# A change to a kernel

A Trainium2 kernel in raw Bass. Each change is traced through the code before it is run; then its result is given, and at the end why.

## The inputs

The reference program's inputs, by name, type and shape:

~~~text
L0_attn_a_x: float32 [1, 2048, 128]
L0_attn_a_w_qkv: float32 [384, 128]
L0_attn_a_w_out: float32 [128, 128]
L0_attn_b_ln_scale: float32 [128]
L0_attn_b_ln_bias: float32 [128]
L0_attn_b_Wq: float32 [128, 1024]
L0_attn_b_Wkv: float32 [128, 512]
L0_attn_b_qn_scale: float32 [64]
L0_attn_b_qn_bias: float32 [64]
L0_attn_b_kn_scale: float32 [64]
L0_attn_b_kn_bias: float32 [64]
L0_attn_b_Wout: float32 [1024, 128]
L0_ffn_Wqkv: float32 [6, 128, 3072]
L0_ffn_q_scale: float32 [6, 64]
L0_ffn_k_scale: float32 [6, 64]
L0_ffn_Wo: float32 [6, 1024, 128]
L0_ffn_ln_g: float32 [6, 128]
L0_ffn_ln_b: float32 [6, 128]
L0_ffn_W1: float32 [6, 128, 682]
L0_ffn_b1: float32 [6, 682]
L0_ffn_W2: float32 [6, 341, 128]
L0_ffn_b2: float32 [6, 128]
~~~

## The kernel

This version passes the check below. Parts that the changes do not touch are left out, as marked.

~~~python
from contextlib import ExitStack
import numpy as np
import concourse.bass as bass
from concourse import mybir
F32 = mybir.dt.float32
F32R = mybir.dt.float32r
BF16 = mybir.dt.bfloat16
ALU = mybir.AluOpType
ACT = mybir.ActivationFunctionType
AX = mybir.AxisListType
S = 2048
D = 128
NCH = S // 128
NB = S // 512
# ... lines 15 to 17 left out
INNER = H * DH
# ... lines 19 to 21 left out
START = 1
NEG = -1.0e30
def shape_constants():
# ... lines 25 to 39 left out
    t = np.arange(S, dtype=f)
# ... lines 41 to 44 left out
    power = (np.arange(S) % 128) / (WIN // 2)
    scale = base[None, :] ** power[:, None]
    sign = np.where(np.arange(DH) < DH // 2, -1.0, 1.0)
    def chunked(a):
        return a.reshape(NCH, 128, DH).transpose(1, 0, 2).reshape(128, NCH * DH).astype(f)
# ... lines 50 to 57 left out
    cols = [hi_q * 1.0 - lo_q, lo_q * 1.0, hi_k * 1.0 - lo_k, lo_k * 1.0,
            ((r == 24) | (r == 25)) * 1.0,
            np.where(i < 64, 1.0, -1.0), np.where(i < 64, 0.0, 1.0)]
    parts["rows"] = np.stack(cols, 1).astype(f)
    parts["sum_rows"] = ((i[:, None] // 32 == i[None, :] // 32) & (i[:, None] % 32 == 8)).astype(f)
    at, place = 0, {}
# ... lines 64 to 66 left out
    return np.concatenate(list(parts.values()), 1), place
def build(nc, A, out, place, stages=("A", "S0", "B", "S1")):
    n_const = A["shape_constants"].shape[1]
    ctx = ExitStack()
    with ctx:
        def sem(name):
            return ctx.enter_context(nc.semaphore(name))
        def sb(name, shape, dt=F32, at=ctx):
            return at.enter_context(nc.sbuf_tensor(name, shape, dt))
# ... lines 76 to 86 left out
        XM = sb("XM", [128, S])
        XA = sb("XA", [128, S + 1])
        XB = sb("XB", [128, S + 1])
        centred = sb("centred", [128, S])
        normed = sb("normed", [128, S])
        squares = sb("squares", [128, 2, 512])
        variance = sb("variance", [128, NCH])
        rstd = sb("rstd", [128, NCH])
# ... lines 95 to 101 stand in the diff
        wout_nat = sb("wout_nat", [128, D], F32, mem)
        wq_rows = sb("wq_rows", [128, 16, 32], F32, mem)
        wk_rows = sb("wk_rows", [128, 16, 32], F32, mem)
# ... lines 105 to 113 left out
        QT = sb("QT", [128, S], F32R, mem)
        KT = sb("KT", [128, S], F32R, mem)
        V4 = sb("V4", [128, NCH, 4, 32], F32, mem)
# ... lines 117 to 124 left out
        out_nat = sb("out_nat", [128, NCH, D], F32, mem)
        mem.close()
        mem = ExitStack()
# ... lines 128 to 133 left out
        b_wo = sb("b_wo", [128, D], F32, mem)
        z2 = XA[:, 1:S + 1]
        b_sum = XB[:, 1:S + 1].rearrange("p (i c) -> p i c", i=2)
        mean2 = sb("mean2", [128, 2], F32, mem)
        b_variance = sb("b_variance", [128, 8 * NB], F32, mem)
        b_rstd = sb("b_rstd", [128, 8 * NB], F32, mem)
        QA = [[sb(f"QA{i}{h}", [128, S], F32R, mem) for h in range(2)] for i in range(2)]
        QB = [[sb(f"QB{i}{h}", [66, S], F32R, mem) for h in range(2)] for i in range(2)]
# ... lines 142 to 148 stand in the diff
        b_hi = sb("b_hi", [32, 128], F32R, mem)
        b_lo = sb("b_lo", [32, 128], F32R, mem)
        Pb = sb("Pb", [128, B_RING, 1024], F32, mem)
        Oc = sb("Oc", [128, 512], F32, mem)
        b_inv = sb("b_inv", [128, 512], F32, mem)
        Ob = sb("Ob", [128, 512], F32, mem)
        mem.close()
        mem = ExitStack()
# ... lines 157 to 165 left out
        rot = [sb(f"rot{i}", [128, NCH * DH], F32, mem) for i in range(4)]
# ... lines 167 to 191 left out
        names = ("consts_in x_in wa_in setup_pool setup_dve setup_act xm_done "
                 "ln_mean ln_centred ln_square ln_var ln_eps ln_pow ln_diag ln_bc ln_half ln_done "
# ... lines 194 to 197 left out
                 "rq_done rk_done qn_done kn_done max_done sub_done pt_mm pt_sb sum_done inv_done on_done xb_done "
                 "w1_mm gelu_done hid_done w2_mm f_done stack_in stack_out "
                 "tr_x tr_wo wa_rows a_w a_qk a_round a_scaled a_split a_v a_vsb a_s1 a_max a_comb a_neg a_nt "
# ... lines 201 to 207 stand in the diff
        LN_S1 = LN_B + 2 + 4 * 3
        block = ctx.enter_context(nc.Block())
        def pe_mean(pe, o, src):
# ... lines 211 to 225 left out
        def pool_rstd(pool, m, b):
            pool.wait_ge(s["ln_eps"], START + m + 1)
            pool.tensor_tensor(rstd[:, 4 * b:4 * b + 4], variance[:, 4 * b:4 * b + 4], minus_half[:, 0:4], ALU.pow)\
                .then_inc(s["ln_pow"], 1)
        def dve_centre(dve, o, m, b, src):
            dve.wait_ge(s["ln_mean"], START + m + 1)
            dve.tensor_tensor(centred[:, b * 512:b * 512 + 512], src, o[:, 0:512], ALU.subtract)\
               .then_inc(s["ln_centred"], 1)
        def dve_eps(dve, o, m, b, eps):
            dve.wait_ge(s["ln_var"], START + m + 1)
            dve.tensor_scalar(variance[:, 4 * b:4 * b + 4], o[:, 512:516], eps, None, ALU.add)\
               .then_inc(s["ln_eps"], 1)
        def dve_diag(dve, m, b):
            dve.wait_ge(s["ln_pow"], START + m + 1)
# ... lines 240 to 275 left out
        def dve_affine(dve, idx, dst, g, bias):
            def finish(b, c, r):
                cols = slice(b * 512, b * 512 + 512)
                dve.tensor_tensor(dst[:, cols], c, r, ALU.mult).then_inc(s["ln_half"], 1)
                dve.wait_ge(s["ln_half"], START + idx * NB + b + 1)
                dve.tensor_scalar(dst[:, cols], dst[:, cols], g, bias, ALU.mult, ALU.add)\
                   .then_inc(s["ln_done"], 1)
            return finish
        def dve_plain(dve, idx, dst):
            def finish(b, c, r):
                dve.tensor_tensor(dst[:, b * 512:b * 512 + 512], c, r, ALU.mult).then_inc(s["ln_half"], 1)
                dve.wait_ge(s["ln_half"], START + idx * NB + b + 1)
                dve.sem_inc(s["ln_done"], 1)
            return finish
        LAST = NCH + 2
        def steps(eng, lam, step, start=0, end=LAST):
            def one(c, at=None):
                static = isinstance(c, int)
                at = c if static else at
                step(lam * NCH + c, c, at % 2, at < NCH, 1 <= at <= NCH, 2 <= at <= NCH + 1, at >= 3)
# ... lines 296 to 306 left out
        def back_to(g, c, k):
            return g - min(c, k) if isinstance(c, int) else g - k
# ... lines 309 to 314 left out
        def sp_stack(sp, call):
# ... lines 316 to 321 left out
            def layer(L, following):
# ... lines 323 to 334 left out
                sp.wait_ge(s["y_mm"], START + lam * NCH)
# ... lines 336 to 349 left out
                def window_values(g, c, par, front, mid, late, back):
# ... lines 351 to 353 left out
                    sp.sem_inc(s["passed"], 1)
                    sp.wait_ge(s["pv_mm"], START + back_to(g, c, 1))
                    for x in range(2):
                        cols = slice(512 * x, 512 * x + 512)
# ... lines 358 to 371 left out
        def pe_stack(pe, call):
            n0 = LN_S0 if call == 0 else LN_S1
            with pe.Fori(0, DEPTH) as L:
                lam = L + DEPTH * call
                pe.wait_ge(s["w_lo_done"], START + first_third(call) + 3 * (L + 1))
                def project_in(o, par, third):
                    for i in range(2):
                        cols = slice(third * INNER + i * 512, third * INNER + (i + 1) * 512)
# ... lines 380 to 384 left out
                def step(g, c, par, front, mid, late, back):
                    if front:
                        pe.wait_ge(s["xc_done"], START + g + 1)
                        pe.wait_ge(s["q_evac"], START + g)
                        pe.wait_ge(s["kT_sb"], START + back_to(g, c, 1))
                        project_in(slot[0], par, 0).then_inc(s["q_mm"], 1)
                    if mid:
                        pe.wait_ge(s["qn_done"], START + g)
                        pe.wait_ge(s["xb_done"], START + 2 * back_to(g, c, 3))
# ... lines 394 to 397 left out
                    if front:
                        pe.wait_ge(s["v_sb"], START + g)
                        project_in(slot[3], par, 1).then_inc(s["k_mm"], 1)
# ... lines 401 to 424 left out
                    if late:
                        pe.wait_ge(s["pt_sb"], START + g - 1)
                        pe.wait_ge(s["vs_in"], START + VS * (g - 1))
                        pe.sem_inc(s["passed"], 1)
# ... lines 429 to 437 left out
                    if front:
                        pe.wait_ge(s["k_evac"], START + g + 1)
                        project_in(slot[3], par, 2).then_inc(s["v_mm"], 1)
# ... lines 441 to 466 left out
                def mean(b):
                    if b == 0:
                        pe.wait_ge(s["kT_sb"], START + (lam + 1) * NCH)
                    pe.wait_ge(s["xb_done"], START + 2 * (lam * NCH) + 8 * (b + 1))
# ... lines 471 to 484 left out
                for b in range(NB):
# ... lines 486 to 489 left out
                    for t, (j, a, m) in enumerate(tiles_of(b)):
                        if b == 0 and t == 0:
                            pe.wait_ge(s["xb_done"], START + 2 * (lam + 1) * NCH)
                            pe.wait_ge(s["on_done"], START + (lam + 1) * NCH)
                            pe.wait_ge(s["v_sb"], START + (lam + 1) * NCH)
# ... lines 495 to 512 left out
        def act_stack(act, call):
# ... lines 514 to 519 left out
            with act.Fori(0, DEPTH) as L:
                lam = L + DEPTH * call
                third = first_third(call) + 3 * (L + 1)
                def step(g, c, par, front, mid, late, back):
# ... lines 524 to 544 left out
                    if late:
                        act.wait_ge(s["pt_mm"], START + g - 1)
                        act.wait_ge(s["pv_mm"], START + back_to(g, c, 2))
# ... lines 548 to 560 left out
                    if back:
                        act.wait_ge(s["ot_mm"], START + g - 2)
                        act.wait_ge(s["y_mm"], START + back_to(g, c, 3))
# ... lines 564 to 572 left out
                steps(act, lam, step, 0, NCH)
                act_square(act, n, 0)
                act.wait_ge(s["v_mm"], START + (lam + 1) * NCH)
                round_third(third, 0)
                steps(act, lam, step, NCH + 1, NCH + 1)
                round_third(third + 1, 1)
                steps(act, lam, step, NCH + 2, LAST)
# ... lines 580 to 591 left out
        def pool_stack(pool, call):
            n0 = LN_S0 if call == 0 else LN_S1
            def rest_of_third(count, i):
                cols = slice(i * INNER, (i + 1) * INNER)
                pool.wait_ge(s["w_hi_done"], START + count + 1)
                pool.tensor_tensor(w_lo[:, cols], w_raw[:, :], w_hi[:, cols].bitcast(F32), ALU.subtract)\
# ... lines 598 to 600 left out
            with pool.Fori(0, DEPTH) as L:
# ... lines 602 to 617 left out
                def step(g, c, par, front, mid, late, back):
                    if front:
# ... lines 620 to 626 left out
                        pool.tensor_tensor(rot_out[0][:, :], rot_out[0][:, :], rot_sin[0], ALU.add)\
# ... lines 628 to 636 left out
        def dve_stack(dve, call):
            n0 = LN_S0 if call == 0 else LN_S1
            with dve.Fori(0, DEPTH) as L:
                lam = L + DEPTH * call
                def take_chunk(g, c, par, used):
                    dve.wait_ge(s["v_mm"], START + used)
                    x = XA[:, bass.ds(c * 128, 128)]
                    dve.tensor_copy(x_hi[par][:, :], x).then_inc(s["xh_done"], 1)
                    dve.wait_ge(s["xh_done"], START + g + 1)
                    dve.tensor_tensor(x_lo[par][:, :], x, x_hi[par][:, :].bitcast(F32), ALU.subtract)\
                       .then_inc(s["xc_done"], 1)
                dve.wait_ge(s["stack_in"], START + NB * (call + 1) * 2)
                dve.wait_ge(s["f_done"], START + 2 * NB * lam)
                take_chunk(lam * NCH, 0, 0, lam * NCH)
                take_chunk(lam * NCH + 1, 1, 1, lam * NCH)
                dve.wait_ge(s["scales_in"], START + (lam + 1) * 96)
                dve.wait_ge(s["bk_done"], START + lam * NCH)
                for i, name in enumerate(("rot_q_cos", "rot_q_sin", "rot_k_cos", "rot_k_sin")):
                    dve.tensor_tensor(rot[i][:, :].rearrange("p (c d) -> p c d", d=DH),
                                      const(name).rearrange("p (c d) -> p c d", d=DH),
                                      qk_scales[:, i:i + 1, :].to_broadcast([128, NCH, DH]), ALU.mult)\
# ... lines 658 to 666 left out
                def norm_squared(i, g, squared, summed, used, done):
                    dve.wait_ge(s[squared], START + g + 1)
                    dve.tensor_reduce(norm2[i][:, :], heads(sq[:, :]), AX.X, ALU.add).then_inc(s[summed], 1)
# ... lines 670 to 673 left out
                def normalise(i, g, summed, inverted, done):
                    dve.wait_ge(s[summed], START + g + 1)
                    dve.wait_ge(s[inverted], START + g + 1)
                    v = heads(rot_out[i][:, :])
                    dve.tensor_tensor(v, v, inv_norm[i][:, :].unsqueeze(2).to_broadcast([128, H, DH]), ALU.mult)\
# ... lines 679 to 686 stand in the diff
                                          AX.X, ALU.max).then_inc(s["max_done"], 1)
                        dve.wait_ge(s["max_done"], START + g - 1)
                        dve.wait_ge(s["pt_mm"], START + back_to(g, c, 2))
                        dve.tensor_tensor(probs[:, :].rearrange("p (j x k) -> p j x k", x=2, k=64), by_bank,
                                          row_max[:, :].rearrange("p (x j) -> p j x", x=2).unsqueeze(3)
                                          .to_broadcast([128, 8, 2, 64]), ALU.subtract).then_inc(s["sub_done"], 1)
                    if front:
                        cos_half(0, g, c, "q_copy", "tq_mm", "aq_done")
                        norm_squared(0, g, "q_evac", "cq_done", "iq_done", "nq_done")
                    if late:
                        dve.wait_ge(s["probs_exp"], START + g - 1)
                        dve.tensor_reduce(row_sum[:, :], heads(probs[:, :]), AX.X, ALU.add).then_inc(s["sum_done"], 1)
                        dve.wait_ge(s["sum_done"], START + g - 1)
                        dve.reciprocal(row_inv[:, :], row_sum[:, :]).then_inc(s["inv_done"], 1)
                    if front:
                        cos_half(1, g, c, "k_copy", "tk_mm", "ak_done")
                        norm_squared(1, g, "k_evac", "ck_done", "ik_done", "nk_done")
                    if late:
                        dve.wait_ge(s["pv_mm"], START + g - 1)
                        dve.wait_ge(s["inv_done"], START + g - 1)
                        dve.wait_ge(s["ot_mm"], START + back_to(g, c, 2))
# ... lines 708 to 710 left out
                    if front:
                        dve.wait_ge(s["ak_done"], START + g + 1)
                        dve.wait_ge(s["bk_done"], START + g + 1)
                        dve.tensor_tensor(rot_out[1][:, :], rot_out[1][:, :], rot_sin[1], ALU.add)\
# ... lines 715 to 720 stand in the diff
                        dve.wait_ge(s["y_mm"], START + g - 2)
                        t0 = (c - 3) * 128
                        for p, o in ((slice(0, 64), 0), (slice(64, 128), 1)):
                            dve.tensor_tensor(XB[p, bass.ds(t0 + o, 128)], XA[p, bass.ds(t0 + o, 128)],
                                              slot[1][p, 0:128], ALU.add).then_inc(s["xb_done"], 1)
                idx = n0 + 1 + L
                n = idx * NB
                finish = dve_affine(dve, idx, normed, ffn_cols[:, 0:1], ffn_cols[:, 1:2])
                def centre(b):
                    dve.wait_ge(s["xb_done"], START + 2 * (lam * NCH) + 8 * (b + 1))
                    dve_centre(dve, slot[0], n + b, b, XB[:, b * 512:b * 512 + 512])
                steps(dve, lam, step, 0, NCH)
                centre(0)
                steps(dve, lam, step, NCH + 1, NCH + 1)
                dve_eps(dve, slot[0], n, 0, 1e-5)
                steps(dve, lam, step, NCH + 2, NCH + 2)
# ... lines 737 to 739 left out
                for b in range(NB):
# ... lines 741 to 743 left out
                    for t, (j, a, m) in enumerate(tiles_of(b)):
# ... lines 745 to 748 left out
                        dve.scalar_tensor_tensor(out=hidden[0:m, j, :], in0=slot[j + 1][0:m, 0:512],
                                                 scalar=b1[0:m, 0, j:j + 1], in1=gate[0:m, j, :],
                                                 op0=ALU.add, op1=ALU.mult).then_inc(s["hid_done"], 1)
# ... lines 752 to 756 left out
                    for p, o in ((slice(0, 64), 0), (slice(64, 128), 1)):
                        cols = slice(b * 512 + o, b * 512 + o + 512)
                        dve.scalar_tensor_tensor(out=XA[p, cols], in0=slot[b % 3 + 1][p, 0:512], scalar=ffn_cols[p, 2:3],
                                                 in1=XB[p, cols], op0=ALU.add, op1=ALU.add).then_inc(s["f_done"], 1)
            dve.wait_ge(s["f_done"], START + 2 * NB * DEPTH * (call + 1))
            for b in range(NB):
                for p, o in ((slice(0, 64), 0), (slice(64, 128), 1)):
                    dve.tensor_tensor(XM[p, b * 512:b * 512 + 512], XM[p, b * 512:b * 512 + 512],
                                      XA[p, b * 512 + o:b * 512 + o + 512], ALU.add).then_inc(s["xm_done"], 1)
# ... lines 766 to 769 left out
        A_TILES = [(i, u) for i in range(NCH) for u in range(1 + (i >= 8))]
# ... lines 771 to 783 left out
        def pe_setup(pe):
            pe.wait_ge(s["consts_in"], START + 16)
            pe.wait_ge(s["x_in"], START + 16)
            for c in range(NCH):
# ... lines 788 to 798 left out
        def act_setup(act):
            act.wait_ge(s["tr_x"], START + 1)
            for i in range(2):
                act.activation(XM[:, i * 1024:(i + 1) * 1024], slot[i][:, :], ACT.Copy).then_inc(s["setup_act"], 1)
# ... lines 803 to 830 left out
        def sp_first(sp):
            with sp.Fori(0, 4) as g:
                sp.wait_ge(s["a_hi"], START + g + 1)
                sp.sem_inc(s["passed"], 1)
# ... lines 835 to 844 left out
        def pe_first(pe):
# ... lines 846 to 849 left out
            with pe.Fori(0, 4) as g:
# ... lines 851 to 887 left out
                def scores(n):
                    qb, k = units[n]
                    c0 = max(0, 128 * (k - 4 * qb))
                    for half in range(2):
                        h2 = 2 * n + half
                        if h2 >= 3:
                            pe.wait_ge(s["a_exp"], START + 2 * A_UNITS * g + h2 - 2)
                        for e in range(2):
                            hh = 2 * half + e
                            rows = slice(32 * hh, 32 * hh + A_PE_ROWS + 2)
                            diag = k >= 4 * qb
                            o = slot[h2 % 3]
                            mm = pe.matmul(o[:, 512 * e + c0:512 * e + 512], KT[rows, 128 * k:128 * k + 128],
                                           QT[rows, 512 * qb + c0:512 * qb + 512], start=True, stop=True)
                            if diag:
                                mm = pe.matmul(o[:, 512 * e + c0:512 * e + c0 + 128], ident_b[:, :], mask_kq[:, :],
                                               start=False, stop=True, skip_group_check=True)
                        mm.then_inc(s["a_s"], 1)
                def values(n):
                    qb, k = units[n]
                    c0 = max(0, 128 * (k - 4 * qb))
                    pe.wait_ge(s["a_exp"], START + 2 * A_UNITS * g + 2 * n + 2)
                    if k == 0:
                        pe.wait_ge(s["a_osb"], START + 4 * g + qb)
                    for hh in range(4):
                        mm = pe.matmul(slot[3][32 * hh:32 * hh + 32, c0:512], V4[:, k, hh, :],
                                       Pa[:, (2 * n + hh // 2) % 4, 512 * (hh % 2) + c0:512 * (hh % 2) + 512],
                                       start=(k == 0), stop=(k >= 4 * qb), skip_group_check=True)
                    mm.then_inc(s["a_pv"], 1)
                def sums(qb):
                    pe.wait_ge(s["a_osb"], START + 4 * g + qb + 1)
                    pe.wait_ge(s["a_yadd"], START + 4 * g + qb)
                    pe.matmul(slot[3][:, 512:1024], const("sum_rows"), Oa[:, :], start=True, stop=True)\
                      .then_inc(s["a_bc"], 1)
                def project(qb):
                    pe.wait_ge(s["a_on"], START + 4 * g + qb + 1)
                    pe.matmul(slot[3][:, 512:1024], go_w[:, :], On[:, :], start=True, stop=True)\
                      .then_inc(s["a_y"], 1)
# ... lines 926 to 976 left out
        def dve_first(dve):
            dve.wait_ge(s["setup_act"], START + 2)
            dve_norm(dve, LN_A, lambda b: XM[:, b * 512:b * 512 + 512], 1e-5, dve_plain(dve, LN_A, normed))
            dve.wait_ge(s["setup_act"], START + 3)
            dve.wait_ge(s["setup_dve"], START + 3)
            with dve.Fori(0, 4) as g:
# ... lines 983 to 988 left out
                for b in range(NB):
                    dve.wait_ge(s["a_scaled"], START + 4 * g + b + 1)
                    cols = slice(b * 512, b * 512 + 512)
                    dve.scalar_tensor_tensor(out=QT[:, cols], in0=slot[b][:, 0:512], scalar=const("rows")[:, 1:2],
                                             in1=scaled[:, b % 2, 0:512], op0=ALU.mult, op1=ALU.add)
                    dve.scalar_tensor_tensor(out=KT[:, cols], in0=slot[b][:, 512:1024], scalar=const("rows")[:, 3:4],
                                             in1=scaled[:, b % 2, 512:1024], op0=ALU.mult, op1=ALU.add)\
# ... lines 996 to 1011 left out
                dve.tensor_tensor(neg_lo[:, :], slot[0][0:64, 0:128], neg_hi[:, :].bitcast(F32), ALU.subtract)\
                   .then_inc(s["a_lo"], 1)
                for qb in range(NB):
# ... lines 1015 to 1019 left out
                    cols = slice(qb * 512, qb * 512 + 512)
                    dve.tensor_tensor(XM[:, cols], XM[:, cols], slot[3][:, 512:1024], ALU.add)\
                       .then_inc(s["a_yadd"], 1)
        def xm_ready(eng, call):
# ... lines 1024 to 1027 left out
            else:
                eng.wait_ge(s["b_yadd"], START + (32 if "B" in stages else 0))
# ... lines 1030 to 1032 left out
        def pe_into(pe, call):
            pe_norm(pe, ln_into(call), lambda b: XM[:, b * 512:b * 512 + 512],
                    lambda b: xm_ready(pe, call))
        def dve_into(dve, call):
            n = ln_into(call)
            xm_ready(dve, call)
            def finish(b, c, r):
# ... lines 1040 to 1044 left out
                dve.sem_inc(s["ln_half"], 1)
                dve.sem_inc(s["ln_done"], 1)
            dve_norm(dve, n, lambda b: XM[:, b * 512:b * 512 + 512], 1e-5, finish)
            dve.memset(kT[:, :, :], 0.0)
            dve.memset(V[1][:, :], 0.0).then_inc(s["stack_out"], 1)
        def sp_grouped(sp):
# ... lines 1051 to 1060 left out
            def rows_of_pair(p, par):
                sp.wait_ge(s["b_his"], START + p + 1)
                sp.sem_inc(s["passed"], 1)
# ... lines 1064 to 1067 left out
                for hh in range(2):
                    for j in range(2):
                        sp.dma_start(QB[par][hh][64 + j:65 + j, :].bitcast(F32),
# ... lines 1071 to 1076 left out
        def ln_k(kv):
            return LN_B + 2 + 3 * kv
        def ln_q(kv, pr):
# ... lines 1080 to 1086 stand in the diff
                ready(b)
                pe.matmul(slot[b][:, 0:512], b_w[:, which, :], z2[:, b * 512:b * 512 + 512], start=True, stop=True)\
                  .then_inc(s["ln_mean"], 1)
# ... lines 1090 to 1100 left out
                mm.then_inc(s["ln_bc"], 1)
        def pool_heads(pool, n):
            for b in range(NB):
# ... lines 1104 to 1109 stand in the diff
                dve.wait_ge(s["ln_var"], START + m + b + 1)
                dve.tensor_scalar(b_variance[:, 8 * b:8 * b + 8], slot[b][:, 512:520], 1e-6, None, ALU.add)\
                   .then_inc(s["ln_eps"], 1)
            def spread(b):
                dve.wait_ge(s["ln_pow"], START + m + b + 1)
# ... lines 1115 to 1118 left out
            finish = dve_affine(dve, n, normed, g, bias)
# ... lines 1120 to 1132 left out
        def pe_max_unit(pe, p, par, keys, n, o):
            hh, i, u = n // 32, n // 2 % 16, n % 2
            kA, kB = keys
            if n % 32 == 0:
                pe_operands(pe, p, hh)
# ... lines 1138 to 1149 stand in the diff
        def pe_pair(pe, p, par, following):
            pe.wait_ge(s["b_dma"], START + 64 * (p + 1))
            pe.wait_ge(s["wo_done"], START + p + 1)
            def scores(n):
                if n >= 2:
                    pe.wait_ge(s["b_exp"], START + B_UNITS * p + n - 1)
                qb, k = n // 16, n % 16
                o = slot[n % 2]
                for hh in range(2):
                    pe.matmul(o[:, 512 * hh:512 * hh + 512], KA[:, 128 * k:128 * k + 128],
                              QA[par][hh][:, 512 * qb:512 * qb + 512], start=True, stop=False)
                    mm = pe.matmul(o[:, 512 * hh:512 * hh + 512], KB[:, 128 * k:128 * k + 128],
                                   QB[par][hh][:, 512 * qb:512 * qb + 512], start=False, stop=True)
                mm.then_inc(s["b_s"], 1)
            def values(n):
                qb, k = n // 16, n % 16
                pe.wait_ge(s["b_exp"], START + B_UNITS * p + n + 1)
                if k == 0:
                    pe.wait_ge(s["b_rnd"], START + NB * p + qb)
                for hh in range(2):
                    mm = pe.matmul(slot[3][64 * hh:64 * hh + 64, 0:512], Vb[:, k, :],
                                   Pb[:, n % B_RING, 512 * hh:512 * hh + 512], start=(k == 0), stop=(k == 15),
                                   skip_group_check=True)
# ... lines 1173 to 1209 stand in the diff
        def pe_grouped(pe):
            pe_norm(pe, LN_B, lambda b: XM[:, b * 512:b * 512 + 512],
                    lambda b: pe.wait_ge(s["xm_done"], START + XM0))
            pe_norm(pe, LN_B + 1, lambda b: normed[:, b * 512:b * 512 + 512],
# ... lines 1214 to 1219 left out
            pe_heads(pe, ln_q(0, 0), 1)
            pe.wait_ge(s["b_klo"], START + 1)
            for n in range(B_UNITS):
                if n >= 4:
                    pe.wait_ge(s["b_max"], START + n - 3)
                pe_max_unit(pe, 0, 0, (KA_next, KB_next), n, slot[n % 4])
            pe_turn_maxima(pe, 0)
            pe.wait_ge(s["b_los"], START + 1)
            def group(kv, last):
                pe.wait_ge(s["wv_done"], START + kv + 1)
                for k in range(NCH):
# ... lines 1231 to 1235 left out
                pe_heads(pe, ln_q(kv, 1), 1)
                pe.wait_ge(s["b_kcur"], START + kv * 2 + 2)
                pe_pair(pe, kv * 2, 0, (kv * 2 + 1, 1, (KA, KB)))
                if not last:
# ... lines 1240 to 1242 left out
                    pe_heads(pe, ln_q(kv + 1, 0), 1,
                             lambda b: pe.wait_ge(s["ln_done"], START + ln_k(kv + 1) * NB + b + 1))
                    pe.wait_ge(s["b_klo"], START + kv + 2)
                pe_pair(pe, kv * 2 + 1, 1, None if last else (kv * 2 + 2, 0, (KA_next, KB_next)))
# ... lines 1247 to 1251 left out
        def act_queries(act, n, p, par):
            act_norm(act, n)
            act.wait_ge(s["ln_done"], START + (n + 1) * NB)
            for hh in range(2):
                r = slice(64 * hh, 64 * hh + 64)
                act.activation(QA[par][hh][0:64, :], normed[r, :], ACT.Copy).then_inc(s["b_qhi"], 1)
            act.activation(QB[par][1][0:64, :], normed[64:128, :], ACT.Copy).then_inc(s["b_qhi"], 1)
        def act_keys(act, kv):
            act_norm(act, ln_k(kv))
            act.wait_ge(s["ln_done"], START + (ln_k(kv) + 1) * NB)
            act.activation(KA_next[:, :], normed[:, :], ACT.Copy).then_inc(s["b_khi"], 1)
# ... lines 1263 to 1266 left out
        def act_pair(act, p, following):
            def take_output(qb):
                act.wait_ge(s["b_pv"], START + B_UNITS * p + 16 * (qb + 1))
                act.wait_ge(s["b_on"], START + NB * p + qb)
                act.activation(Oc[:, :], slot[3][:, 0:512], ACT.Copy).then_inc(s["b_rnd"], 1)
            for n in range(B_UNITS):
                act.wait_ge(s["b_s"], START + B_UNITS * p + n + 1)
                if n >= B_RING:
                    m = n - B_RING
# ... lines 1276 to 1282 stand in the diff
                act_maxima(act, following)
        def act_grouped(act):
            act_norm(act, LN_B)
            act_norm(act, LN_B + 1)
            act_keys(act, 0)
            act_queries(act, ln_q(0, 0), 0, 0)
            act_maxima(act, 0)
            def group(kv, last):
# ... lines 1291 to 1293 left out
                act.activation(KA[:, :], KA_next[:, :].bitcast(F32), ACT.Copy).then_inc(s["b_kcur"], 1)
                act_queries(act, ln_q(kv, 1), kv * 2 + 1, 1)
                act_pair(act, kv * 2, kv * 2 + 1)
                if not last:
                    act_keys(act, kv + 1)
                    act_queries(act, ln_q(kv + 1, 0), kv * 2 + 2, 0)
# ... lines 1300 to 1303 left out
        def pool_pair(pool, p):
            for qb in range(NB):
                for k in range(1, 16):
                    n = 16 * qb + k
                    done = 60 * p + 15 * qb + k - 1
                    pool.wait_ge(s["b_exp"], START + B_UNITS * p + n + 1)
# ... lines 1310 to 1313 left out
                    pool.tensor_tensor(b_sum[:, qb % 2, :],
                                       Pb[:, (n - 1) % B_RING, :] if k == 1 else b_sum[:, qb % 2, :],
                                       Pb[:, n % B_RING, :], ALU.add).then_inc(s["b_psum"], 1)
        def pool_grouped(pool):
# ... lines 1318 to 1330 stand in the diff
            group(3, True)
        def dve_queries(dve, n, p, par):
            dve_heads(dve, n, b_cols[:, 2:3], b_cols[:, 3:4])
            for hh in range(2):
                r = slice(64 * hh, 64 * hh + 64)
                dve.wait_ge(s["b_qhi"], START + 3 * p + hh + 1)
                dve.tensor_tensor(QA[par][hh][64:128, :], normed[r, :], QA[par][hh][0:64, :].bitcast(F32),
                                  ALU.subtract).then_inc(s["b_qlo"], 1)
                if hh == 0:
                    dve.tensor_copy(QB[par][0][0:64, :], QA[par][0][0:64, :].bitcast(F32)).then_inc(s["b_qlo"], 1)
# ... lines 1341 to 1347 stand in the diff
            dve.tensor_copy(b_w[:, 0, 64:128], b_wkv[:, bass.ds(kv * 64, 64)]).then_inc(s["wk_done"], 1)
        def dve_query_weights(dve, p):
            dve.tensor_copy(b_w[:, 1, :], b_wq[:, bass.ds(p * 128, 128)]).then_inc(s["wq_done"], 1)
        def dve_out_weights(dve, p):
            dve.tensor_copy(b_wo[:, :], b_wout[:, :, :].rearrange("p j n -> p (j n)")[:, bass.ds(p * 128, 128)])\
               .then_inc(s["wo_done"], 1)
        def dve_max_unit(dve, p, n, o):
            dve.wait_ge(s["b_s1"], START + B_UNITS * p + n + 1)
            dve.tensor_reduce(b_pmax[:, n // 2, n % 2:n % 2 + 1], o[:, :], AX.X, ALU.max).then_inc(s["b_max"], 1)
        def dve_negate_maxima(dve, p):
            dve.wait_ge(s["b_max"], START + B_UNITS * (p + 1))
# ... lines 1359 to 1362 left out
        def dve_maxima_rest(dve, p):
            dve.wait_ge(s["b_his"], START + p + 1)
            dve.tensor_tensor(b_lo[:, :], slot[2][0:32, 512:640], b_hi[:, :].bitcast(F32), ALU.subtract)\
               .then_inc(s["b_los"], 1)
        def dve_pair(dve, p, following):
            def invert(qb, j):
                if j == 0:
                    dve.wait_ge(s["b_lsum"], START + NB * p + qb + 1)
                cols = slice(128 * j, 128 * j + 128)
                dve.reciprocal(b_inv[:, cols], slot[3][:, 512 + 128 * j:640 + 128 * j]).then_inc(s["b_invd"], 1)
            def scale(qb):
                dve.wait_ge(s["b_rnd"], START + NB * p + qb + 1)
# ... lines 1375 to 1388 stand in the diff
                    invert(n // 16 - 1, n % 16 - 3)
                if n >= 16 and n % 16 == 7:
                    scale(n // 16 - 1)
            if following is not None:
                dve_negate_maxima(dve, following)
            for j in range(4):
                invert(NB - 1, j)
# ... lines 1396 to 1407 stand in the diff
                dve.memset(mean2[64 * j:64 * j + 64, j:j + 1], 1.0 / DH).then_inc(s["b_ones"], 1)
            dve_norm(dve, LN_B, lambda b: XM[:, b * 512:b * 512 + 512], 1e-5, dve_plain(dve, LN_B, normed))
            dve.wait_ge(s["wb_in"], START + WB_IN)
            dve_norm(dve, LN_B + 1, lambda b: normed[:, b * 512:b * 512 + 512], 1e-6,
# ... lines 1412 to 1414 left out
            for m, w in parts:
                dve.tensor_reduce(m, w, AX.X, ALU.add).then_inc(s["wsum_done"], 1)
            dve.tensor_scalar(b_cols[:, 2:4], b_cols[:, 2:4], DH ** -0.5, None, ALU.mult).then_inc(s["b_ones"], 1)
# ... lines 1418 to 1420 left out
            for m, w in parts:
                n = w.shape[1]
                dve.tensor_tensor(w, w, m.unsqueeze(2).to_broadcast([128, n, DH]), ALU.subtract)\
                   .then_inc(s["wcen_done"], 1)
            dve.wait_ge(s["wcen_done"], START + 2)
            dve.wait_ge(s["b_ones"], START + 6)
# ... lines 1427 to 1429 left out
            dve_queries(dve, ln_q(0, 0), 0, 0)
            for n in range(B_UNITS):
                dve_max_unit(dve, 0, n, slot[n % 4])
            dve_negate_maxima(dve, 0)
            dve_maxima_rest(dve, 0)
            def group(kv, last):
# ... lines 1436 to 1442 stand in the diff
                if not last:
                    dve_key_weights(dve, kv + 1)
                    dve_query_weights(dve, kv * 2 + 2)
                    dve_keys(dve, kv + 1)
                    dve_queries(dve, ln_q(kv + 1, 0), kv * 2 + 2, 0)
# ... lines 1448 to 1451 left out
        def final_ready(eng):
            if "S1" in stages:
                eng.wait_ge(s["xm_done"], START + 16)
            elif "B" in stages:
                eng.wait_ge(s["b_yadd"], START + 32)
# ... lines 1457 to 1460 left out
        def pe_out(pe):
            final_ready(pe)
            for c in range(NCH):
                mm = pe.transpose(slot[c // 8][:, (c % 8) * 128:(c % 8) * 128 + 128], XM[:, c * 128:c * 128 + 128],
                                  ident)
                if c % 8 == 7:
                    mm.then_inc(s["tr_out"], 1)
        def act_out(act):
            final_ready(act)
            for i in range(2):
                act.wait_ge(s["tr_out"], START + i + 1)
                act.activation(out_nat[:, 8 * i:8 * i + 8, :].rearrange("p c d -> p (c d)"), slot[i][:, :], ACT.Copy)\
                   .then_inc(s["out_sb"], 1)
        def sp_out(sp):
            for i in range(2):
                sp.wait_ge(s["out_sb"], START + i + 1)
                sp.dma_start(out[0, 1024 * i:1024 * i + 1024, :].rearrange("(c p) d -> p c d", p=128),
                             out_nat[:, 8 * i:8 * i + 8, :]).then_inc(s["out_done"], 16)
            sp.wait_ge(s["out_done"], START + 32)
        def start_counts(eng, which):
            for name in names[which::5]:
                eng.sem_inc(s[name], START)
# ... lines 1483 to 1580 left out
~~~

## The check

Each version is built for the chip and then run in the instruction-level simulator with its race detector on. The run must end, and the outputs must be finite and agree with the reference within bounds. A version can fail by a data race, a semaphore race, a deadlock, NaN or inf, wrong values, a read of memory that it has not written, or a refusal by the build. The simulator fills memory that was never written with NaN and refuses most reads of bytes that still belong to an earlier tile.

## Change 1, to the kernel above

~~~diff
--- before.py
+++ after.py
@@ -95,7 +95,7 @@
         diag = sb("diag", [128, 2, 512])
         slot = [ctx.enter_context(nc.psum_tensor(f"slot{i}", [128, 1024], F32)) for i in range(4)]
         rows_dram = nc.dram_tensor("rows_dram", (2, 64, 128), F32).ap()
-        B_RING = 3
+        B_RING = 4
         mem = ExitStack()
         x_nat = sb("x_nat", [128, NCH, D], F32, mem)
         wqkv_nat = sb("wqkv_nat", [128, 3, D], F32, mem)
@@ -142,7 +142,7 @@
         KA = sb("KA", [128, S], F32R, mem)
         KB = sb("KB", [66, S], F32R, mem)
         KA_next = sb("KA_next", [128, S], F32R, mem)
-        KB_next = sb("KB_next", [64, S], F32R, mem)
+        KB_next = sb("KB_next", [66, S], F32R, mem)
         Vb = sb("Vb", [128, NCH, 64], F32, mem)
         b_pmax = sb("b_pmax", [128, 32, 2], F32, mem)
         b_nmax = sb("b_nmax", [128, 128], F32, mem)
@@ -201,7 +201,7 @@
                  "a_hi a_lo a_dma a_s a_exp a_pv a_osb a_bc a_inv a_on a_y a_yadd "
                  "wb_in wsum_done wmean_done wcen_done wk_done wq_done wv_done wo_done b_rnd b_qhi b_qlo b_khi b_klo b_kcur b_v b_vsb "
                  "b_s1 b_max b_comb b_neg b_nt b_his b_los b_dma b_s a_rows b_rows passed b_psum b_lsum "
-                 "b_exp b_pv b_invd b_on b_y b_yadd b_ones tr_out out_sb out_done ").split()
+                 "b_exp b_pv b_invd b_on b_y b_yadd b_ones b_zero tr_out out_sb out_done ").split()
         s = {n: sem(n) for n in names}
         LN_A, LN_S0 = 0, int("A" in stages)
         LN_B = LN_S0 + (1 + DEPTH) * ("S0" in stages)
@@ -679,8 +679,6 @@
                        .then_inc(s[done], 1)
                 def step(g, c, par, front, mid, late, back):
                     by_bank = slot[2][:, :].rearrange("p (x j k) -> p j x k", x=2, k=64)
-                    if front and (not isinstance(c, int) or 0 < c < NCH - 1):
-                        take_chunk(g + 1, c + 1, 1 - par, back_to(g, c, 0))
                     if late:
                         dve.wait_ge(s["s_mm"], START + g - 1)
                         dve.tensor_reduce(row_max[:, :], slot[2][:, :].rearrange("p (h k) -> p h k", h=H),
@@ -715,6 +713,8 @@
                            .then_inc(s["rk_done"], 1)
                     if front:
                         normalise(0, g, "rq_done", "iq_done", "qn_done")
+                    if front and (not isinstance(c, int) or 0 < c < NCH - 1):
+                        take_chunk(g + 1, c + 1, 1 - par, back_to(g, c, 0))
                     if front:
                         normalise(1, g, "rk_done", "ik_done", "kn_done")
                     if back:
@@ -1080,7 +1080,7 @@
             return LN_B + 3 + 3 * kv + pr
         B_UNITS = 64
         def unit_y(n):
-            return n // 16 - 1 if n >= 16 and n % 16 == 9 else None
+            return n // 16 - 1 if n >= 16 and n % 16 == 10 else None
         def pe_heads(pe, n, which, ready=lambda b: None):
             m = n * NB
             for b in range(NB):
@@ -1104,6 +1104,14 @@
                 pool.wait_ge(s["ln_eps"], START + n * NB + b + 1)
                 pool.tensor_tensor(b_rstd[:, 8 * b:8 * b + 8], b_variance[:, 8 * b:8 * b + 8], minus_half[:, 0:8],
                                    ALU.pow).then_inc(s["ln_pow"], 1)
+        def pool_queries(pool, n, p, par):
+            pool_heads(pool, n)
+            pool.wait_ge(s["ln_pow"], START + (n + 1) * NB)
+            pool.sem_inc(s["passed"], 1)
+            for hh in range(2):
+                pool.memset(QB[par][hh][64:66, :].bitcast(F32), 0.0).then_inc(s["b_zero"], 1)
+                pool.wait_ge(s["b_zero"], START + 2 * p + hh + 1)
+                pool.sem_inc(s["passed"], 1)
         def dve_heads(dve, n, g, bias):
             m = n * NB
             def eps(b):
@@ -1138,12 +1146,13 @@
             for a in (0, 512):
                 cols = slice(1024 * u + a, 1024 * u + a + 512)
                 pe.matmul(o[:, a:a + 512], QA[par][hh][:, 128 * i:128 * i + 128], kA[:, cols], start=True, stop=False)
-                mm = pe.matmul(o[:, a:a + 512], QB[par][hh][0:64, 128 * i:128 * i + 128], kB[0:64, cols],
+                mm = pe.matmul(o[:, a:a + 512], QB[par][hh][:, 128 * i:128 * i + 128], kB[:, cols],
                                start=False, stop=True)
             mm.then_inc(s["b_s1"], 1)
         def pe_operands(pe, p, hh):
             pe.wait_ge(s["b_qhi"], START + 3 * p + (3 if hh else 1))
             pe.wait_ge(s["b_qlo"], START + 3 * p + (3 if hh else 2))
+            pe.wait_ge(s["b_zero"], START + 2 * p + hh + 1)
         def pe_turn_maxima(pe, p):
             pe.wait_ge(s["b_neg"], START + p + 1)
             pe.transpose(slot[2][:, 512:640], b_nmax[:, :], ident).then_inc(s["b_nt"], 1)
@@ -1173,37 +1182,42 @@
                 mm.then_inc(s["b_pv"], 1)
             def sums(qb):
                 pe.wait_ge(s["b_psum"], START + 60 * p + 15 * (qb + 1))
-                pe.wait_ge(s["b_invd"], START + 4 * (NB * p + qb))
+                pe.wait_ge(s["b_yadd"], START + NB * p + qb)
                 for hh in range(2):
                     mm = pe.matmul(slot[3][64 * hh:64 * hh + 64, 512:1024], ones[:, 0:64],
                                    b_sum[:, qb % 2, 512 * hh:512 * hh + 512], start=True, stop=True,
                                    skip_group_check=True)
                 mm.then_inc(s["b_lsum"], 1)
-            def project(qb, o):
+            def project(qb):
                 pe.wait_ge(s["b_on"], START + NB * p + qb + 1)
-                pe.matmul(o, b_wo[:, :], Ob[:, :], start=True, stop=True).then_inc(s["b_y"], 1)
-            for n in range(B_UNITS):
-                scores(n)
-                qb = unit_y(n)
+                pe.wait_ge(s["b_invd"], START + 4 * (NB * p + qb + 1))
+                pe.matmul(slot[3][:, 512:1024], b_wo[:, :], Ob[:, :], start=True, stop=True).then_inc(s["b_y"], 1)
+            def maxima(n):
                 if following is not None:
                     q, q_par, keys = following
                     if n:
                         pe.wait_ge(s["b_max"], START + B_UNITS * q + n)
+                    pe_max_unit(pe, q, q_par, keys, n, slot[2])
+            for n in range(0, B_UNITS, 2):
+                qb = unit_y(n)
                 if qb is not None:
-                    project(qb, slot[2][:, 0:512])
-                    pe.wait_ge(s["b_yadd"], START + NB * p + qb + 1)
-                if following is not None:
-                    pe_max_unit(pe, q, q_par, keys, n, slot[2])
+                    project(qb)
+                maxima(n)
+                scores(n)
+                scores(n + 1)
+                maxima(n + 1)
                 if n:
+                    values(n - 2)
                     values(n - 1)
                 if n >= 16 and n % 16 == 2:
                     sums(n // 16 - 1)
+            values(B_UNITS - 2)
             values(B_UNITS - 1)
+            sums(NB - 1)
             if following is not None:
                 pe_turn_maxima(pe, following[0])
-            sums(NB - 1)
+            project(NB - 1)
             pe.wait_ge(s["b_rnd"], START + NB * (p + 1))
-            project(NB - 1, slot[3][:, 0:512])
             pe.wait_ge(s["b_yadd"], START + NB * (p + 1))
             if following is not None:
                 pe.wait_ge(s["b_los"], START + following[0] + 1)
@@ -1276,7 +1290,7 @@
                     act.wait_ge(s["b_pv"], START + B_UNITS * p + m + 1)
                     act.wait_ge(s["b_psum"], START + 60 * p + 15 * (m // 16) + max(m % 16, 1))
                 act.activation(Pb[:, n % B_RING, :], slot[n % 2][:, :], ACT.Exp).then_inc(s["b_exp"], 1)
-                if n % 16 == 0 and n:
+                if n % 16 == 1 and n > 1:
                     take_output(n // 16 - 1)
             take_output(NB - 1)
             if following is not None:
@@ -1318,13 +1332,13 @@
             for n in (LN_B, LN_B + 1):
                 pool_norm(pool, n)
             pool_heads(pool, ln_k(0))
-            pool_heads(pool, ln_q(0, 0))
+            pool_queries(pool, ln_q(0, 0), 0, 0)
             def group(kv, last):
-                pool_heads(pool, ln_q(kv, 1))
+                pool_queries(pool, ln_q(kv, 1), kv * 2 + 1, 1)
                 pool_pair(pool, kv * 2)
                 if not last:
                     pool_heads(pool, ln_k(kv + 1))
-                    pool_heads(pool, ln_q(kv + 1, 0))
+                    pool_queries(pool, ln_q(kv + 1, 0), kv * 2 + 2, 0)
                 pool_pair(pool, kv * 2 + 1)
             with pool.Fori(0, 3) as kv:
                 group(kv, False)
@@ -1341,7 +1355,7 @@
         def dve_keys(dve, kv):
             dve_heads(dve, ln_k(kv), b_cols[:, 4:5], b_cols[:, 5:6])
             dve.wait_ge(s["b_khi"], START + kv + 1)
-            dve.tensor_tensor(KB_next[:, :], normed[0:64, :], KA_next[0:64, :].bitcast(F32), ALU.subtract)\
+            dve.tensor_tensor(KB_next[0:64, :], normed[0:64, :], KA_next[0:64, :].bitcast(F32), ALU.subtract)\
                .then_inc(s["b_klo"], 1)
         def dve_key_weights(dve, kv):
             dve.tensor_copy(b_w[:, 0, 0:64], b_wkv[:, bass.ds(kv * 64, 64)])
@@ -1375,14 +1389,14 @@
                 dve.wait_ge(s["b_invd"], START + 4 * (NB * p + qb + 1))
                 dve.wait_ge(s["b_y"], START + NB * p + qb)
                 dve.tensor_tensor(Ob[:, :], Oc[:, :], b_inv[:, :], ALU.mult).then_inc(s["b_on"], 1)
-            def add(qb, o):
+            def add(qb):
                 dve.wait_ge(s["b_y"], START + NB * p + qb + 1)
                 cols = slice(qb * 512, qb * 512 + 512)
-                dve.tensor_tensor(XM[:, cols], XM[:, cols], o, ALU.add).then_inc(s["b_yadd"], 1)
+                dve.tensor_tensor(XM[:, cols], XM[:, cols], slot[3][:, 512:1024], ALU.add).then_inc(s["b_yadd"], 1)
             for n in range(B_UNITS):
                 qb = unit_y(n)
                 if qb is not None:
-                    add(qb, slot[2][:, 0:512])
+                    add(qb)
                 if following is not None:
                     dve_max_unit(dve, following, n, slot[2])
                 if n >= 16 and 3 <= n % 16 < 7:
@@ -1396,12 +1410,13 @@
             scale(NB - 1)
             if following is not None:
                 dve_maxima_rest(dve, following)
-            add(NB - 1, slot[3][:, 0:512])
+            add(NB - 1)
         def dve_grouped(dve):
             dve.wait_ge(s["xm_done"], START + XM0)
             for j in range(2):
                 dve.memset(mean2[:, j:j + 1], 0.0).then_inc(s["b_ones"], 1)
             dve.memset(b_nmax[:, :], 0.0)
+            dve.memset(KB_next[64:66, :].bitcast(F32), 1.0)
             dve.memset(KB[64:66, :].bitcast(F32), 1.0).then_inc(s["b_ones"], 1)
             dve.wait_ge(s["b_ones"], START + 3)
             for j in range(2):
@@ -1436,7 +1451,7 @@
                 dve.tensor_copy(b_w[:, 2, 0:64], b_wkv[:, bass.ds(kv * 64 + 256, 64)]).then_inc(s["wv_done"], 1)
                 dve_query_weights(dve, kv * 2 + 1)
                 dve_out_weights(dve, kv * 2)
-                dve.tensor_copy(KB[0:64, :], KB_next[:, :].bitcast(F32)).then_inc(s["b_kcur"], 1)
+                dve.tensor_copy(KB[0:64, :], KB_next[0:64, :].bitcast(F32)).then_inc(s["b_kcur"], 1)
                 dve_queries(dve, ln_q(kv, 1), kv * 2 + 1, 1)
                 dve_pair(dve, kv * 2, kv * 2 + 1)
                 dve_out_weights(dve, kv * 2 + 1)
~~~

### Trace

1. Hunks in order.
- `B_RING` goes 3 to 4: `Pb` becomes [128, 4, 1024] F32, 4096 bytes more per partition.
- `KB_next` grows from 64 to 66 rows.
- Semaphore `b_zero` is new.
- `take_chunk` moves from the head of the DVE `step` to after `normalise(0, ...)`; it touches `x_hi`, `x_lo`, `xh_done`, `xc_done`.
- `unit_y` fires at remainder 10, not 9.
- `pool_queries` is new: Pool memsets of `QB[par][hh][64:66]`.
- `pe_max_unit` contracts 66 rows, and `pe_operands` waits on `b_zero`.
- `pe_pair`: units go two at a time, `project` moves to `slot[3][:, 512:1024]`, `sums` waits on `b_yadd`.
- ACT `take_output` moves to n % 16 == 1.
- `pool_grouped` calls `pool_queries` for the query heads.
- `dve_keys` and the copy into `KB` slice `KB_next[0:64]`.
- `add` reads slot 3.
- A memset of `KB_next[64:66]` to 1.0 is added.

2. Space. `KB_next` costs nothing, as fewer partitions reserve the same bytes. `Pb` grows by 4096 bytes. Lines 76 to 86 and 128 to 133 are left out, so the total cannot be formed. The printed stage-B buffers come to roughly 128 KiB with `Pb` at 16 KiB. The printed common ones add about 48 KiB, leaving about 32 KiB of the 208 usable for the rest. Nothing printed shows an overflow.

3. `take_chunk`. At c=1 it is called for chunk 2 with buffer 0 and waits `v_mm >= START + g`, so chunk 0's last projection has read that buffer. At c=14 it takes chunk 15; chunks 0 and 1 are taken before the loop. Its own wait for chunk g+1 is `xh_done >= START+g+2`, which matches the count.
Can the delay close a cycle? `normalise(0, g)` needs the q chain of chunk g, whose `q_mm` comes from PE step g. `xc_done` for chunk g+1 is first needed by PE at the head of step g+1. No printed wait of PE step g asks for it, so there is no cycle. In `dve_stack`, XA is written only in the FFN loop.

4. Zero rows, first write. `pool_queries(…, 0, 0)` increments `b_zero` to START+1 and START+2. PE's `pe_operands` for p=0 waits START+1 at n=0 and START+2 at n=32. For p=1 the values are START+3 and START+4, issued by `pool_queries(..., kv*2+1, 1)` before `pool_pair(kv*2)`. Apart from the `START` that `start_counts` adds, only Pool raises the semaphore, and it waits between its two increments, so the semaphore is unambiguous. Pool writes SBUF in float32 through a bitcast, from partition 64; no PSUM operand occurs.

5. Zero rows, overwrite. Could the memset for p=2 hit `QB[0]` while pair 0's scores still read it? PE issues `pe_heads(ln_q(kv+1,0))` after `pe_pair(kv*2)`; the Trainium skill's TensorE page states that matmuls complete in program order. Its `ln_var` increment leads to DVE's `ln_eps`, for which Pool waits, and the memset follows the `ln_pow` wait. Pair 0's row DMA landed before `b_dma` released PE. Closed.
The next DMA into those rows waits `b_his >= START+p+1`. That follows `b_nt`, which PE raises after every maxima matmul and therefore after `b_zero`. The DMA cannot be overwritten by the zeros, nor maxima see the DMA's rows.
ACT and DVE write only partitions 0:64 of `QB`; those bytes are disjoint from 64:66.

6. Key rows. Maxima read `kB[:, cols]`, all 66 rows. `KB[64:66]` is set to 1.0 by the existing memset and `KB_next[64:66]` by the new one just before it. The new memset has no increment, but the next DVE memset carries `b_ones`, DVE is a strict FIFO, and PE's first read comes after many further DVE completions (`b_klo`). Is it cleared later? `dve_keys` writes `KB_next[0:64]` only. Zero times one adds nothing to the maxima, and both factors are written.

7. `pe_pair`, first trips with a following pair. n=0: `maxima(0)` waits for `b_qhi`, `b_qlo`, `b_zero` of p+1; ACT, DVE and Pool all do the queries before their pair loops. Then `scores(0)`, `scores(1)` into slots 0 and 1, and `maxima(1)` waits for unit 0's reduction. n=2: `scores(2)` waits for exp 0, `scores(3)` for exp 1, then `values(0)`, `values(1)`.
Ring: exp n-1 needs pv of n-5, and PE has issued values through n-3 by iteration n. `b_psum` for m=0 needs unit 1's add, so exp 0 and exp 1 only. No cycle.

8. Middle trip. Iteration 16: scores 16 and 17, values 14 and 15. ACT does exp 17, then `take_output(0)`, which waits `b_pv` 16; satisfied. Iteration 18: `scores(19)` needs exp 17 only, then `maxima(19)`. `values(16)` with k=0 waits `b_rnd` 1, supplied by that `take_output`. `values(17)` and `sums(0)` follow. DVE at n=19 reduces slot 2 first, then waits `b_lsum`; PE's `maxima(19)` stood before `sums(0)`, so both move. DVE scales at n=23. PE at n=26 projects before `maxima(26)`, and DVE at n=26 adds before its reduction of unit 26. The sequence agrees. The hits 26, 42, 58 are all even, so stepping by two loses none.

9. Bank 1 of slot 3. Order: `sums(qb)`, four inverts, `project(qb)` after `b_invd >= 4*(NB*p+qb+1)`, `add(qb)`, then `sums(qb+1)` after `b_yadd >= NB*p+qb+1`. The dropped `b_invd` wait in `sums` is covered by the `project` wait. Values and `take_output` use bank 0 of slot 3, a different bank, so the collision rule on the skill's PSUM page is not met. `project` and `sums` both start their group afresh, and `first_mm` clears only that bank.
`add` has one PSUM and one SBUF input, which VectorE accepts.

10. Last trip. After values 62 and 63, `sums(3)` waits `b_psum` 60 and `b_yadd` 3; the three adds at 26, 42, 58 supply it. `pe_turn_maxima` waits `b_neg`, which DVE raises before its last inverts. DVE inverts and scales; PE projects; DVE waits `b_his`, which depends on ACT after `take_output(3)` and on PE's transpose, both already reachable. Then `add(3)` and PE's `b_yadd` wait end. With `following` None the same order holds without maxima.

11. Ring across pairs. Exps 0 to 3 of the next pair reuse slots of units 60 to 63. `sums(3)` already waited for all 60 Pool adds and PE completed every value, and the next scores come after both. Slots 0 and 1 are covered by `values(62)` and `values(63)`, which wait for exp.
Slot 2: `maxima(0)` has no `b_max` wait, but the `b_qlo` wait follows the DVE reads of the heads, and `b_los` covers the turned maxima.

12. Remaining uncertainty: Pool lines 1310 to 1313, the omitted allocations, and whether stage-S0 engines still use the bytes under `KB_next[64:66]` when DVE writes them after `xm_done`. The last is a memset beside an equal one on `KB`; the layout is unprinted.

13. Weighing. No printed line gives a fault. The riskiest new access is the Pool memset of `QB[par][hh][64:66]` against the earlier pair's scores; `pool.wait_ge(s["ln_pow"], START + (n + 1) * NB)`, fed through `ln_eps` and PE's `ln_var`, closes it. The forecast is a pass, with the unseen space total and earlier-stage overlay as the residual risk.

Verdict before the run: it passes the check (chance of passing: 83 in 100).

### Result

The version passed the check. It also gave the right result on a Trainium2 chip.

## Why change 1 passed

A near version failed with a data race:

~~~text
RaceCondition: Serialization hazard (Pool instruction with Q7 core 4 writing SBUF partitions 64-79 then Pool instruction with Q7 core 0 writing SBUF partitions 64-79): the earlier instruction is Pool instruction #750 and engine Pool is only synchronized with Pool instructions through #748 when the current instruction issues; two Q7 cores both reading, or both writing, the same 16 SBUF partitions at the same time can corrupt data and hang the Pool engine (seen on trn2 hardware). Make the Pool engine wait for the earlier instruction's completion before it issues the current one.
Earlier instruction:
[cut]
~~~

From that version to this one:

~~~diff
--- before.py
+++ after.py
@@ -1105,8 +1105,12 @@
                 pool.tensor_tensor(b_rstd[:, 8 * b:8 * b + 8], b_variance[:, 8 * b:8 * b + 8], minus_half[:, 0:8],
                                    ALU.pow).then_inc(s["ln_pow"], 1)
-        def pool_queries(pool, n, par):
+        def pool_queries(pool, n, p, par):
             pool_heads(pool, n)
+            pool.wait_ge(s["ln_pow"], START + (n + 1) * NB)
+            pool.sem_inc(s["passed"], 1)
             for hh in range(2):
                 pool.memset(QB[par][hh][64:66, :].bitcast(F32), 0.0).then_inc(s["b_zero"], 1)
+                pool.wait_ge(s["b_zero"], START + 2 * p + hh + 1)
+                pool.sem_inc(s["passed"], 1)
         def dve_heads(dve, n, g, bias):
             m = n * NB
@@ -1329,11 +1333,11 @@
                 pool_norm(pool, n)
             pool_heads(pool, ln_k(0))
-            pool_queries(pool, ln_q(0, 0), 0)
+            pool_queries(pool, ln_q(0, 0), 0, 0)
             def group(kv, last):
-                pool_queries(pool, ln_q(kv, 1), 1)
+                pool_queries(pool, ln_q(kv, 1), kv * 2 + 1, 1)
                 pool_pair(pool, kv * 2)
                 if not last:
                     pool_heads(pool, ln_k(kv + 1))
-                    pool_queries(pool, ln_q(kv + 1, 0), 0)
+                    pool_queries(pool, ln_q(kv + 1, 0), kv * 2 + 2, 0)
                 pool_pair(pool, kv * 2 + 1)
             with pool.Fori(0, 3) as kv:
~~~

The place most likely to break was Pool following itself. `pool_heads` ends in `pool.tensor_tensor(b_rstd[:, 8 * b:8 * b + 8], ...)`, which starts at partition 0, so core 4 writes partitions 64-79. The new `pool.memset(QB[par][hh][64:66, :]...)` starts at partition 64, so core 0 serves that group. The buffers differ, but the partitions are shared.

The deciding rule comes from the message: two Q7 cores both writing, or both reading, the same 16 partitions at once can corrupt data and hang Pool. The Trainium skill's GPSIMD page supplies the ground: completion of one Pool instruction does not hold back the next.

The near version had no wait there, and its message reports core 4 and then core 0 on 64-79. The pair is likely the last `pow` and the first memset. `pool.wait_ge(s["ln_pow"], START + (n + 1) * NB)` keeps this version right by waiting for every `pow`.

The `b_zero` waits guard the way back, from core 0 to core 4 in the next full-height Pool instruction; a version lacking only those is not run. Between the two memsets the core is the same. The caller hunk supplies `p`, from which `START + 2 * p + hh + 1` is counted.

The trace in hindsight. The forecast was right. Step 13 decided it by finding no fault, but no step asked which Q7 core serves partitions 64-79.

Step 13 is not false, but it credits a wait not needed for that purpose when it says the `ln_pow` wait "closes it" for the earlier pair's scores: the `ln_eps` wait already in `pool_heads` orders the memset after those matmuls. The `ln_pow` wait orders Pool behind its own `pow`.

Step 2's "roughly 128 KiB" recounts to 127,496 bytes, 124.5 KiB, so about 35 KiB remain, not "about 32 KiB".

The `ln_var` increment in step 5, "XA is written only in the FFN loop" in step 3 and step 12's overlay rested on left-out lines. The pass settles the space total for the build.

To carry over. When a Pool instruction starting at a nonzero partition is added beside full-height Pool instructions, recount which Q7 core serves each 16 partitions, and look for a wait on the earlier instruction's completion on both sides, even if the buffers differ.
